# A change to a kernel

A Trainium2 kernel in Tile for eight cores. Each change is traced through the code before it is run; then its result is given, and at the end why.

## The inputs

From the reference program:

~~~python
kernel_name = 'mk_perceiver_d1_seqx_r4_394631'
~~~

The reference program's inputs, by name, type and shape, before any split over the cores:

~~~text
x: bfloat16 [128, 32, 256]
ctx_768: bfloat16 [128, 257, 192]
L0_xattn_Wq: bfloat16 [256, 512]
L0_xattn_Wk: bfloat16 [192, 512]
L0_xattn_Wv: bfloat16 [192, 512]
L0_xattn_Wo: bfloat16 [512, 256]
L0_xattn_bo: bfloat16 [256]
L0_attn_ln_g: bfloat16 [256]
L0_attn_ln_b: bfloat16 [256]
L0_attn_Wx: bfloat16 [256, 256]
L0_attn_Ww: bfloat16 [256, 256]
L0_attn_bw: bfloat16 [256]
L0_attn_Wk: bfloat16 [256, 256]
L0_attn_Wv: bfloat16 [256, 256]
L0_attn_Wr: bfloat16 [256, 256]
L0_attn_Wo: bfloat16 [256, 256]
L0_ffn_U1: bfloat16 [256, 64]
L0_ffn_V1: bfloat16 [64, 1024]
L0_ffn_b1: bfloat16 [1024]
L0_ffn_U2: bfloat16 [1024, 64]
L0_ffn_V2: bfloat16 [64, 256]
L0_ffn_b2: bfloat16 [256]
~~~

## The kernel

This version passes the check below.

~~~python
import numpy as np
import ml_dtypes
import concourse.bass as bass
from concourse import mybir
from concourse.libnrt import PhysicalAddress, get_dma_mask_from_physical, logical_to_physical_core_id
BF = mybir.dt.bfloat16
F32 = mybir.dt.float32
U32 = mybir.dt.uint32
AF = mybir.ActivationFunctionType
OP = mybir.AluOpType
EPS = 1e-5
LIM = 40.0
def input_shard_spec():
    s = ("core_a", "core_b", "hbm")
    return {"x": (s, None, None), "ctx_768": (s, None, None)}
def _consts():
    ident = np.eye(128)
    mr = np.zeros((128, 256))
    mk = np.zeros((128, 256))
    sel = np.zeros((128, 256))
    for b in range(4):
        o = 32 * b
        for i in range(16):
            t = 16 + i
            c = b * 16 + i
            mr[o + 16:o + t + 1, c] = -1
            sel[o + t, c] = -1
            mk[o + i + 1:o + 16, c] = -1
        for k in range(2):
            m = 8 + 16 * k
            for i in range(8):
                c = 64 + b * 16 + k * 8 + i
                mr[o + m:o + m + i + 1, c] = -1
                sel[o + m + i, c] = -1
                s = m - 8 + i
                mk[o + s + 1:o + m, c] = -1
        for t in range(32):
            m = (t // 8) * 8 + 4
            c = 128 + b * 32 + t
            sel[o + t, c] = -1
            if t >= m:
                mr[o + m:o + t + 1, c] = -1
                mk[o + m:o + t + 1, c] = 1
            else:
                mr[o + t + 1:o + m, c] = 1
                mk[o + t + 1:o + m, c] = -1
    big = np.concatenate([mr, mk, sel], axis=1)
    selz = np.zeros((128, 8, 64))
    maskl = np.zeros((128, 4, 32))
    maskv = np.zeros((128, 8))
    for h in range(8):
        selz[64, h] = 1
        for b in range(4):
            selz[96 + h * 4 + b, h] = 1
            maskl[96 + h * 4 + b, b] = 1
            for g in range(4):
                maskv[g * 32 + h * 4 + b, h] = 1
    maskk = np.zeros((128, 4, 8, 4))
    for t in range(4):
        for half in range(2):
            maskk[64 * half:64 * half + 64, t, 2 * t + half, :] = 1
    e0 = np.zeros((128, 128))
    e0[0] = 1
    allc = np.concatenate([ident, big, selz.reshape(128, 512), maskl.reshape(128, 128), maskv,
                           maskk.reshape(128, 128), e0], axis=1).astype(ml_dtypes.bfloat16)
    dm = np.zeros((128, 2, 32), np.float32)
    for b in range(4):
        for s in range(32):
            for t in range(s, (s // 8) * 8 + 8):
                dm[32 * b + s, :, t] = 1
    ind = np.zeros((128, 4, 2, 128))
    es = np.zeros((128, 4, 32))
    for p in range(128):
        h4, si = p // 32, p % 32
        es[p, :, si] = 1
        for b in range(4):
            for hh in range(2):
                ind[p, b, hh, 96 + (4 * hh + h4) * 4 + b] = 1
    safe = np.concatenate([ind.reshape(128, 1024), es.reshape(128, 128)], axis=1).astype(ml_dtypes.bfloat16)
    return allc, dm.reshape(128, 64), safe
def kernel(tc, ins, outs):
    nc = tc.nc
    out = outs[0]
    allc_np, dm_np, safe_np = _consts()
    allc_d = nc.inline_tensor(allc_np, name="allc_tbl")
    dm_d = nc.inline_tensor(dm_np, name="dm_tbl")
    safe_d = nc.inline_tensor(safe_np, name="safe_tbl")
    NCC = allc_np.shape[1]
    with tc.sbuf_pool(name="w", bufs=1) as wp, tc.sbuf_pool(name="a", bufs=2) as ap, \
            tc.psum_pool(name="ps", bufs=1) as pp:
        V, S, G, T = nc.vector, nc.scalar, nc.gpsimd, nc.tensor
        def W(shape, dt, name):
            return wp.tile(shape, dt, name=name)
        def MM(shape, dt, name, tag="ma"):
            return pp.tile(shape, dt, name=name, tag=tag, bufs=2)
        S.preload_act_table_set("natural_log_exp_and_others")
        x_sb = W([128, 4, 256], BF, "x_sb")
        xd = ins["x"][:, :, :].flatten_outer_dims().rearrange("(g p) d -> p g d", p=128)
        ident = W([128, 128], BF, "ident")
        wk = W([128, 2, 512], BF, "wk")
        wq = W([128, 2, 512], BF, "wq")
        nc.sync.dma_start(out=x_sb[:, 0], in_=xd[:, 0])
        nc.scalar.dma_start(out=ident[:], in_=allc_d[:, 0:128])
        nc.sync.dma_start(out=wq[:], in_=ins["L0_xattn_Wq"][:, :].rearrange("(k p) c -> p k c", p=128))
        nc.scalar.dma_start(out=wk[:, 0, :], in_=ins["L0_xattn_Wk"][0:128, :])
        nc.scalar.dma_start(out=wk[0:64, 1, :], in_=ins["L0_xattn_Wk"][128:192, :])
        ctx = W([128, 16, 2, 256], BF, "ctx")
        cd = ins["ctx_768"]
        q2 = W([128, 16, 8, 32], BF, "q2")
        cl = W([16, 256], BF, "cl")
        V.memset(cl[:, 192:256], 0.0)
        V.memset(wk[64:128, 1, :], 0.0)
        V.memset(ctx[:, 0:4, :, 192:256], 1.0)
        V.memset(q2[64:128, 0:4], 0.0)
        for b0 in range(4, 16, 4):
            G.memset(ctx[:, b0:b0 + 4, :, 192:256], 1.0)
        def load_ctx(g):
            n = 2 if g == 0 else 4
            for b in range(4 * g, 4 * g + 4, n):
                for j in range(2):
                    nc.sync.dma_start(out=ctx[:, b:b + n, j, 0:192],
                                      in_=cd[b:b + n, j:256:2, :].rearrange("b p d -> p b d"))
        load_ctx(0)
        nc.sync.dma_start(out=x_sb[:, 1:4], in_=xd[:, 1:4])
        nc.scalar.dma_start(out=cl[:, 0:192], in_=cd[:, 256, :])
        tb = W([128, 904], BF, "tb")
        nc.sync.dma_start(out=tb[:], in_=allc_d[:, 896:1800])
        klbd = W([128, 4, 4, 128], BF, "klbd")
        G.memset(klbd[:, :, :, 0:96], 0.0)
        wv1 = W([128, 512], BF, "wv1")
        nc.sync.dma_start(out=wv1[:], in_=ins["L0_xattn_Wv"][0:128, :])
        wv2 = W([128, 512], BF, "wv2")
        w2x = W([128, 4, 512], BF, "w2x")
        G.memset(wv2[64:128], 0.0)
        G.memset(w2x[64:96], 0.0)
        nc.sync.dma_start(out=wv2[0:64, :], in_=ins["L0_xattn_Wv"][128:192, :])
        nc.sync.dma_start(out=w2x[0:64], in_=ins["L0_xattn_Wv"][128:192, :].unsqueeze(1).to_broadcast([64, 4, 512]))
        wo = W([128, 4, 256], BF, "wo")
        nc.sync.dma_start(out=wo[:], in_=ins["L0_xattn_Wo"][:, :].rearrange("(t p) d -> p t d", p=128))
        bo = W([128, 256], BF, "bo")
        nc.sync.dma_start(out=bo[:], in_=ins["L0_xattn_bo"][:].partition_broadcast(128))
        load_ctx(1)
        ws = {}
        def load_ws(n):
            ws[n] = W([128, 2, 256], BF, "a" + n)
            nc.sync.dma_start(out=ws[n][:], in_=ins["L0_attn_" + n][:, :].rearrange("(k p) c -> p k c", p=128))
        for n in ("Wx", "Ww", "Wr"):
            load_ws(n)
        lng = W([128, 2], BF, "lng")
        lnb = W([128, 2], BF, "lnb")
        nc.sync.dma_start(out=lng[:], in_=ins["L0_attn_ln_g"][:].rearrange("(k p) -> p k", p=128))
        nc.sync.dma_start(out=lnb[:], in_=ins["L0_attn_ln_b"][:].rearrange("(k p) -> p k", p=128))
        bw = W([128, 256], BF, "bw")
        G.memset(bw[:], 0.0)
        nc.sync.dma_start(out=bw[0:1, :], in_=ins["L0_attn_bw"][:].unsqueeze(0))
        mm_ = W([128, 768], BF, "mm_")
        load_ws("Wk")
        load_ws("Wv")
        nc.sync.dma_start(out=mm_[:], in_=allc_d[:, 128:896])
        G.memset(q2[64:128, 4:16], 0.0)
        dm = W([128, 64], F32, "dm")
        nc.sync.dma_start(out=dm[:], in_=dm_d[:, :])
        load_ws("Wo")
        load_ctx(2)
        load_ctx(3)
        u1 = W([128, 2, 128], BF, "u1")
        v1 = W([65, 1024], BF, "v1")
        u2 = W([128, 8, 128], BF, "u2")
        v2 = W([65, 256], BF, "v2")
        PT = W([65, 4, 128], BF, "PT")
        QT = W([65, 4, 128], BF, "QT")
        def load_ffn():
            G.memset(u1[:], 0.0)
            G.memset(u2[:], 0.0)
            G.memset(PT[64:65], 1.0)
            G.memset(QT[64:65], 1.0)
            nc.gpsimd.dma_start(out=u1[:, :, 0:64], in_=ins["L0_ffn_U1"][:, :].rearrange("(k p) c -> p k c", p=128))
            nc.gpsimd.dma_start(out=v1[0:64, :], in_=ins["L0_ffn_V1"][:, :])
            nc.gpsimd.dma_start(out=v1[64:65, :], in_=ins["L0_ffn_b1"][:].unsqueeze(0))
            nc.gpsimd.dma_start(out=u2[:, :, 0:64], in_=ins["L0_ffn_U2"][:, :].rearrange("(k p) c -> p k c", p=128))
            nc.gpsimd.dma_start(out=v2[0:64, :], in_=ins["L0_ffn_V2"][:, :])
            nc.gpsimd.dma_start(out=v2[64:65, :], in_=ins["L0_ffn_b2"][:].unsqueeze(0))
        mrk = mm_[:, 0:512]
        msel = mm_[:, 512:768]
        selz = tb[:, 0:512].rearrange("p (h c) -> p h c", h=8)
        maskl = tb[:, 512:640]
        maskv = tb[:, 640:648]
        maskk = tb[:, 648:776].rearrange("p (t h b) -> p t h b", t=4, h=8)
        e0 = tb[:, 776:904]
        NB = 2
        K16 = [W([128, 2, 4, 32], BF, "K16_%d" % i) for i in range(NB)]
        K80 = [W([128, 2, 4, 32], BF, "K80_%d" % i) for i in range(NB)]
        K81 = [W([128, 2, 4, 32], BF, "K81_%d" % i) for i in range(NB)]
        Ac = [W([128, 2, 2, 32], BF, "Ac_%d" % i) for i in range(NB)]
        Abd = [W([128, 2, 2, 4, 32], BF, "Abd_%d" % i) for i in range(NB)]
        def rec_zero():
          for i in range(NB):
            for z in (K16[i], K80[i], K81[i], Ac[i], Abd[i]):
                G.memset(z[:], 0.0)
        mhalf = W([128, 1], F32, "mhalf")
        G.memset(mhalf[:], -0.5)
        def layernorm(src, dst, pre, fold2=False, pool=False):
            st = ap.tile([128, 6], F32, name=pre + "st")
            V.bn_stats(out=st[:], in_=src)
            mv = ap.tile([128, 2], F32, name=pre + "mv")
            V.bn_aggr(out=mv[:], in_=st[:])
            rs = ap.tile([128, 1], F32, name=pre + "rs")
            if pool:
                ve = ap.tile([128, 1], F32, name=pre + "ve")
                V.tensor_scalar(ve[:], mv[:, 1:2], EPS, None, OP.add)
                G.tensor_tensor(rs[:], ve[:], mhalf[:], OP.pow)
            else:
                lv = ap.tile([128, 1], F32, name=pre + "lv")
                vv = ap.tile([128, 1], F32, name=pre + "vv")
                if fold2:
                    V.tensor_scalar(vv[:], mv[:, 1:2], 1.0 + EPS, EPS * EPS, OP.mult, OP.add)
                else:
                    V.tensor_scalar(vv[:], mv[:, 1:2], EPS, None, OP.add)
                S.activation(lv[:], vv[:], AF.Ln)
                S.activation(rs[:], lv[:], AF.Exp, scale=-0.5)
            V.tensor_scalar(dst, src, mv[:, 0:1], rs[:], OP.subtract, OP.mult)
        qT = W([128, 4, 512], BF, "qT")
        q1 = W([128, 16, 8, 32], BF, "q1")
        wkT = W([128, 4, 256], BF, "wkT")
        def queries(g):
            xn = ap.tile([128, 256], BF, name="xn")
            layernorm(x_sb[:, g, :], xn[:], "l1")
            xnT_ps = MM([128, 2, 128], BF, "xnT_ps")
            for k in range(2):
                T.transpose(xnT_ps[:, k, :], xn[:, k * 128:(k + 1) * 128], ident[:])
            xnT = ap.tile([128, 2, 128], BF, name="xnT")
            V.tensor_copy(xnT[:], xnT_ps[:])
            if g == 0:
                wkT_ps = MM([128, 4, 2, 128], BF, "wkT_ps", tag="st")
                for t in range(4):
                    for k in range(2):
                        T.transpose(wkT_ps[:, t, k, :], wk[:, k, t * 128:(t + 1) * 128], ident[:])
                S.copy(wkT[:], wkT_ps[:].rearrange("p t k c -> p t (k c)"))
            q_ps = MM([128, 4, 128], F32, "q_ps")
            for t in range(4):
                for k in range(2):
                    T.matmul(q_ps[:, t, :], wq[:, k, t * 128:(t + 1) * 128], xnT[:, k, :], start=(k == 0), stop=(k == 1))
            qs = qT[:, :, g * 128:(g + 1) * 128]
            S.copy(qs, q_ps[:])
            if g == 0:
                pre["ct"] = ct_pair(0)
            for k in range(2):
                p1 = [MM([128, 4, 128], F32, "qp%d" % half) for half in range(2)]
                for t in range(4):
                    for half in range(2):
                        r = slice(64 * half, 64 * half + 64)
                        T.matmul(p1[half][:, t, :], wkT[r, t, k * 128:(k + 1) * 128], qs[r, t, :], start=True, stop=True)
                for half in range(2):
                    n = 128 if k == 0 else 64
                    o = (q1 if k == 0 else q2)[0:n, 4 * g:4 * g + 4, half:8:2, :].rearrange("p b t s -> p t b s")
                    i_ = p1[half][0:n].rearrange("p t (b s) -> p t b s", b=4)
                    e_ = (V.tensor_copy if half == 0 else S.copy)(o, i_)
                    if half == 0:
                        anchors["dve"] = e_
            if g == 0:
                pre["p"] = scores(0, pre["ct"][:, 0])
        clT = W([128, 2, 16], BF, "clT")
        def leftover():
            clT_ps = MM([128, 2, 16], BF, "clT_ps", tag="mr")
            for k in range(2):
                T.transpose(clT_ps[:, k, :], cl[:, k * 128:(k + 1) * 128], ident[0:16, 0:16])
            V.tensor_copy(clT[:], clT_ps[:])
            clTx = W([128, 2, 4, 8, 4], BF, "clTx")
            for k in range(2):
                V.tensor_copy(clTx[:, k], clT[:, k].rearrange("p (g b) -> p g b", g=4).unsqueeze(2).to_broadcast([128, 4, 8, 4]))
            kl_ps = MM([128, 4, 16], F32, "kl_ps", tag="mr")
            for t in range(4):
                for k in range(2):
                    T.matmul(kl_ps[:, t, :], wk[:, k, t * 128:(t + 1) * 128], clT[:, k, :], start=(k == 0), stop=(k == 1))
            kl = W([128, 4, 16], BF, "kl")
            V.tensor_copy(kl[:], kl_ps[:])
            for g in range(4):
                V.tensor_tensor(klbd[:, g, :, 96:128].rearrange("p t (h b) -> p t h b", h=8),
                                kl[:, :, 4 * g:4 * g + 4].unsqueeze(2).to_broadcast([128, 4, 8, 4]),
                                maskk, OP.mult)
            vl_ps = MM([128, 512], F32, "vl_ps", tag="mr")
            T.matmul(vl_ps[:], clTx[:, 0].rearrange("p g h b -> p (g h b)"), wv1[:], start=True, stop=False)
            T.matmul(vl_ps[:], clTx[:, 1].rearrange("p g h b -> p (g h b)"), wv2[:], start=False, stop=True)
            vl = W([128, 512], BF, "vl")
            V.tensor_tensor(vl[:].rearrange("p (h c) -> p h c", h=8), vl_ps[:].rearrange("p (h c) -> p h c", h=8),
                            maskv.unsqueeze(2).to_broadcast([128, 8, 64]), OP.mult)
            for g in range(4):
                nc.sync.dma_start(out=w2x[96:128, g, :], in_=vl[32 * g:32 * g + 32, :])
        lngf = W([128, 2], F32, "lngf")
        lnbf = W([128, 2], F32, "lnbf")
        wzr = W([128, 2, 512], BF, "wzr")
        xb = W([128, 4, 256], F32, "xb")
        def weights():
            G.tensor_copy(lngf[:], lng[:])
            G.tensor_copy(lnbf[:], lnb[:])
            wxT_ps = MM([128, 2, 2, 128], BF, "wxT_ps", tag="mr")
            for k in range(2):
                for m in range(2):
                    T.transpose(wxT_ps[:, m, k, :], ws["Wx"][:, k, m * 128:(m + 1) * 128], ident[:])
            wxT = W([128, 2, 256], BF, "wxT")
            V.tensor_copy(wxT[:], wxT_ps[:].rearrange("p m k c -> p m (k c)"))
            wxw_ps = MM([128, 2, 256], F32, "wxw_ps", tag="mr")
            for k in range(2):
                for m in range(2):
                    T.matmul(wxw_ps[:, k, :], wxT[:, m, k * 128:(k + 1) * 128], ws["Ww"][:, m, :], start=(m == 0), stop=(m == 1))
            V.tensor_copy(wzr[:, :, 0:256], wxw_ps[:])
            G.tensor_scalar(wzr[:, :, 256:512], ws["Wr"][:], -1.0, None, OP.mult)
        osb = W([128, 4, 256], BF, "osb")
        def left_scores(g, U2, safe=None):
            sl = MM([128, 128], F32, "sl")
            for t in range(4):
                T.matmul(sl[:], klbd[:, g, t, :], qT[:, t, g * 128:(g + 1) * 128], start=(t == 0),
                         stop=(t == 3 and safe is None))
            pl = ap.tile([128, 128], BF, name="pl")
            if safe is None:
                S.activation(pl[96:128], sl[96:128], AF.Exp, scale=0.125)
            else:
                for b in range(4):
                    for hh in range(2):
                        for i in range(2):
                            nmE = ap.tile([128, 128], BF, name="nmE")
                            V.tensor_scalar(nmE[:], safe[:, 1024:1152], nmx[:, b, hh, i:i + 1], None, OP.mult)
                            T.matmul(sl[:], safe[:, (b * 2 + hh) * 128:(b * 2 + hh + 1) * 128], nmE[:], start=False,
                                     stop=(b == 3 and hh == 1 and i == 1))
                slm = ap.tile([128, 128], F32, name="slm")
                V.tensor_tensor(slm[96:128], sl[96:128], maskl[96:128], OP.mult)
                S.activation(pl[96:128], slm[96:128], AF.Exp, scale=0.125)
            plm = ap.tile([128, 128], BF, name="plm")
            G.tensor_tensor(plm[96:128], pl[96:128], maskl[96:128], OP.mult)
            G.tensor_copy(U2[96:128], plm[96:128].unsqueeze(1).to_broadcast([32, 8, 128]))
        nmx = W([128, 4, 2, 2], F32, "nmx")
        acc = W([128, 512], F32, "acc")
        G.memset(acc[:], 0.0)
        ones = W([128, 128], BF, "ones")
        G.memset(ones[:], 1.0)
        def row_max(bb, ctT):
            dg = ap.tile([128, 2, 2, 256], BF, name="dg")
            V.memset(dg[:], 0.0)
            for hh in range(2):
                rm = MM([128, 264], F32, "rm", tag="mr")
                for k in range(2):
                    T.matmul(rm[:, 0:256], (q1 if k == 0 else q2)[:, bb, 4 * hh:4 * hh + 4].rearrange("p h s -> p (h s)"),
                             ctT[:, k, :], start=(k == 0), stop=(k == 1))
                for k in range(2):
                    T.matmul(rm[:, 256:257], (q1 if k == 0 else q2)[:, bb, 4 * hh:4 * hh + 4].rearrange("p h s -> p (h s)"),
                             clT[:, k, bb:bb + 1], start=(k == 0), stop=(k == 1))
                m = ap.tile([128, 1], F32, name="m")
                V.reduce_max(out=m[:], in_=rm[:, 0:257], axis=mybir.AxisListType.X)
                nm = nmx[:, bb % 4, hh]
                hi = ap.tile([128, 1], BF, name="hi")
                V.tensor_scalar(hi[:], m[:], -1.0, None, OP.mult)
                V.tensor_copy(nm[:, 0:1], hi[:])
                V.tensor_tensor(nm[:, 1:2], m[:], nm[:, 0:1], OP.add)
                V.tensor_scalar(nm[:, 1:2], nm[:, 1:2], -1.0, None, OP.mult)
                for i in range(2):
                    V.tensor_scalar(dg[:, hh, i, hh * 128:hh * 128 + 128], ident[:], nm[:, i:i + 1], None, OP.mult)
            return dg
        def ct_pair(bb):
            ct_ps = pp.tile([128, 2, 2, 256], BF, name="ct_ps", tag="ct", bufs=1)
            ctT2 = ap.tile([128, 2, 2, 256], BF, name="ctT2", bufs=3)
            for b2 in range(2):
                for j in range(2):
                    for k in range(2):
                        T.transpose(ct_ps[:, b2, k, j * 128:(j + 1) * 128],
                                    ctx[:, bb + b2, j, k * 128:(k + 1) * 128], ident[:])
            anchors["dve"] = V.tensor_copy(ctT2[:], ct_ps[:])
            return ctT2
        def scores(bb, ctT, safe=None):
            dg = None if safe is None else row_max(bb, ctT)
            st = pp.tile([128, 2, 256], F32, name="st", tag="st", bufs=2)
            for j in range(2):
                for k in range(2):
                    anchors["pe"] = T.matmul(st[:, j, :], ctT[:, k, j * 128:(j + 1) * 128],
                                             (q1 if k == 0 else q2)[:, bb].rearrange("p h s -> p (h s)"),
                                             start=(k == 0), stop=(k == 1 and safe is None))
                if safe is not None:
                    for i in range(4):
                        T.matmul(st[:, j, :], ones[:], dg[:, i // 2, i % 2, :], start=False, stop=(i == 3))
            pT = ap.tile([128, 2, 256], BF, name="pT", bufs=3)
            anchors["act"] = S.activation(pT[:], st[:], AF.Exp, scale=0.125)
            return pT
        anchors, pre = {}, {}
        def attention(g, hook=None, safe=None):
            if safe is None:
                G.tensor_tensor(xb[:, g, :], x_sb[:, g, :], bo[:], OP.add)
            U1 = ap.tile([128, 8, 128], BF, name="U1")
            U2 = ap.tile([128, 8, 128], BF, name="U2")
            for b in range(4):
                bb = 4 * g + b
                if b % 2 == 0:
                    ctT2 = pre.pop("ct", None) or ct_pair(bb)
                pT = pre.pop("p", None) or scores(bb, ctT2[:, b % 2], safe)
                u = pp.tile([128, 2, 256], F32, name="u", tag="u", bufs=1)
                for j in range(2):
                    T.matmul(u[:, 0, :], ctx[:, bb, j, 0:128], pT[:, j, :], start=(j == 0), stop=(j == 1))
                for j in range(2):
                    T.matmul(u[0:96, 1, :], ctx[:, bb, j, 128:224], pT[:, j, :], start=(j == 0), stop=(j == 1))
                V.tensor_copy(U1[:, :, b * 32:(b + 1) * 32], u[:, 0, :].rearrange("p (h s) -> p h s", h=8))
                S.copy(U2[0:96, :, b * 32:(b + 1) * 32], u[0:96, 1, :].rearrange("p (h s) -> p h s", h=8))
                if hook is not None:
                    hook(b)
                if b == (3 if g == 0 else 2) and safe is None:
                    left_scores(g, U2)
            if safe is not None:
                left_scores(g, U2, safe)
            o_ps = MM([128, 4, 128], F32, "o_ps")
            z_ps = MM([128, 4, 128], F32, "z_ps")
            for t in range(4):
                for half in range(2):
                    h = 2 * t + half
                    T.matmul(z_ps[64 * half:64 * half + 64, t, :], selz[:, h, :], U2[:, h, :], start=True, stop=True)
            for t in range(4):
                for half in range(2):
                    h = 2 * t + half
                    o = o_ps[64 * half:64 * half + 64, t, :]
                    T.matmul(o, wv1[:, h * 64:(h + 1) * 64], U1[:, h, :], start=True, stop=False)
                    T.matmul(o, w2x[:, g, h * 64:(h + 1) * 64], U2[:, h, :], start=False, stop=True)
            rz = ap.tile([128, 4, 128], F32, name="rz")
            lz = ap.tile([128, 4, 128], F32, name="lz")
            S.activation(lz[:], z_ps[:], AF.Ln)
            S.activation(rz[:], lz[:], AF.Exp, scale=-1.0)
            if safe is None:
                lc = ap.tile([128, 512], F32, name="lc")
                lzf = lz[:].rearrange("p t c -> p (t c)")
                G.tensor_scalar(lc[:], lzf, LIM, -LIM, OP.min, OP.max)
                G.tensor_tensor(lc[:], lc[:], lzf, OP.subtract)
                G.tensor_tensor(lc[:], lc[:], lc[:], OP.mult)
                G.tensor_tensor(acc[:], acc[:], lc[:], OP.add)
            oT = ap.tile([128, 4, 128], BF, name="oT")
            V.tensor_tensor(oT[:], o_ps[:], rz[:], OP.mult)
            y_ps = MM([128, 256], F32, "y_ps")
            for t in range(4):
                T.matmul(y_ps[:], oT[:, t, :], wo[:, t, :], start=(t == 0), stop=(t == 3))
            x1 = ap.tile([128, 256], F32, name="x1", bufs=4)
            V.tensor_tensor(x1[:], y_ps[:], xb[:, g, :], OP.add)
            return x1
        def recurrence(g, x1, hook=None):
            i = g % NB
            tag = "mr" if g < 3 else "ma"
            xn2 = ap.tile([128, 256], BF, name="xn2")
            layernorm(x1[:], xn2[:], "l2", fold2=True)
            t_ps = MM([128, 2, 128], BF, "t_ps", tag=tag)
            for k in range(2):
                T.transpose(t_ps[:, k, :], xn2[:, k * 128:(k + 1) * 128], ident[:])
            xT = ap.tile([128, 2, 128], BF, name="xT")
            for k in range(2):
                V.tensor_scalar(xT[:, k, :], t_ps[:, k, :], lngf[:, k:k + 1], lnbf[:, k:k + 1], OP.mult, OP.add)
            zr_ps = MM([128, 512], F32, "zr_ps", tag=tag)
            for k in range(2):
                T.matmul(zr_ps[:], xT[:, k, :], wzr[:, k, :], start=(k == 0), stop=False)
            T.matmul(zr_ps[:, 0:256], e0, bw[:], start=False, stop=True)
            ee = ap.tile([128, 512], F32, name="ee")
            S.activation(ee[:], zr_ps[:], AF.Exp)
            lw = ap.tile([128, 512], BF, name="lw")
            S.activation(lw[:], ee[:], AF.Ln, bias=1.0)
            ll = ap.tile([128, 512], BF, name="ll")
            V.tensor_scalar(ll[:], lw[:], 20.0, None, OP.min)
            kv_ps = MM([128, 512], F32, "kv_ps", tag=tag)
            for c in range(2):
                for k in range(2):
                    T.matmul(kv_ps[:, c * 128:(c + 1) * 128], ws["Wk"][:, k, c * 128:(c + 1) * 128], xT[:, k, :],
                             start=(k == 0), stop=(k == 1))
            for k in range(2):
                T.matmul(kv_ps[:, 256:512], xT[:, k, :], ws["Wv"][:, k, :], start=(k == 0), stop=(k == 1))
            kv = ap.tile([128, 512], BF, name="kv")
            S.copy(kv[:], kv_ps[:])
            v = kv[:, 256:512]
            RE = ap.tile([128, 2, 512], BF, name="RE")
            for c in range(2):
                ex = MM([128, 512], F32, "ex", tag=tag)
                T.matmul(ex[:], ll[:, c * 128:(c + 1) * 128], mrk, start=True, stop=False)
                T.matmul(ex[:, 0:256], ll[:, 256 + c * 128:256 + (c + 1) * 128], msel, start=False, stop=True)
                last = S.activation(RE[:, c, :], ex[:], AF.Exp)
            if hook is not None:
                hook(last)
            R = RE[:, :, 0:256]
            kk = kv[:, 0:256].rearrange("p (c b s) -> p c b s", c=2, b=4)
            Kd = ap.tile([128, 2, 4, 32], BF, name="Kd")
            e8 = RE[:, :, 320:384].rearrange("p c (b k s) -> p c b k s", b=4, k=2)
            V.tensor_tensor(K16[i][:, :, :, 0:16], kk[:, :, :, 0:16],
                            RE[:, :, 256:320].rearrange("p c (b s) -> p c b s", b=4), OP.mult)
            V.tensor_tensor(K80[i][:, :, :, 0:8], kk[:, :, :, 0:8], e8[:, :, :, 0, :], OP.mult)
            V.tensor_tensor(K81[i][:, :, :, 16:24], kk[:, :, :, 16:24], e8[:, :, :, 1, :], OP.mult)
            V.tensor_tensor(Kd[:], kk, RE[:, :, 384:512].rearrange("p c (b s) -> p c b s", b=4), OP.mult)
            At = [MM([128, 2, 2, 32], F32, "At%d" % half, tag=tag) for half in range(2)]
            for b in range(4):
                for c in range(2):
                    for half in range(2):
                        r = slice(64 * half, 64 * half + 64)
                        od = At[half][32 * b:32 * b + 32, 0, c, :]
                        dd = At[half][32 * b:32 * b + 32, 1, c, :]
                        T.matmul(od[:, 16:32], K16[i][r, c, b, :], R[r, c, b * 16:b * 16 + 16], start=True, stop=False,
                                 tile_position=(64 * half, 32 * b), skip_group_check=True)
                        T.matmul(od[:, 24:32], K81[i][r, c, b, :], R[r, c, 64 + b * 16 + 8:64 + b * 16 + 16], start=False,
                                 stop=True, tile_position=(64 * half, 32 * b), skip_group_check=True)
                        T.matmul(od[:, 8:16], K80[i][r, c, b, :], R[r, c, 64 + b * 16:64 + b * 16 + 8], start=True, stop=True,
                                 tile_position=(64 * half, 32 * b), skip_group_check=True)
                        T.matmul(dd, Kd[r, c, b, :], R[r, c, 128 + b * 32:128 + b * 32 + 32], start=True, stop=True,
                                 tile_position=(64 * half, 32 * b), skip_group_check=True)
            for half in range(2):
                V.tensor_copy(Ac[i][:, half, :, 8:32], At[half][:, 0, :, 8:32])
                V.copy_predicated(Ac[i][:, half], dm[:].bitcast(U32).rearrange("p (c t) -> p c t", c=2), At[half][:, 1])
            for b in range(4):
                q = slice(32 * b, 32 * b + 32)
                V.tensor_copy(Abd[i][q, :, :, b, :], Ac[i][q])
            g_ps = MM([128, 2, 128], F32, "g_ps", tag=tag)
            for c in range(2):
                for half in range(2):
                    h = 2 * c + half
                    T.matmul(g_ps[64 * half:64 * half + 64, c, :], v[:, h * 64:(h + 1) * 64],
                             Abd[i][:, half, c].rearrange("p b t -> p (b t)"), start=True, stop=True)
            gT = ap.tile([128, 2, 128], BF, name="gT")
            (V.tensor_copy if g == 3 else S.copy)(gT[:], g_ps[:])
            y_ps = MM([128, 256], F32, "y2_ps", tag=tag)
            for c in range(2):
                T.matmul(y_ps[:], gT[:, c, :], ws["Wo"][:, c, :], start=(c == 0), stop=(c == 1))
            x2 = ap.tile([128, 256], F32, name="x2", bufs=4)
            V.tensor_tensor(x2[:], y_ps[:], x1[:], OP.add)
            return x2
        def norm3(g, x2):
            xn3 = ap.tile([128, 256], BF, name="xn3", bufs=4)
            layernorm(x2[:], xn3[:], "l3", pool=(g == 3))
            return xn3
        def rmsT(g, xn3, x3T):
            t_ps = MM([128, 2, 128], BF, "t3_ps", tag="st" if g == 2 else "mr" if g < 2 else "ma")
            for k in range(2):
                T.transpose(t_ps[:, k, :], xn3[:, k * 128:(k + 1) * 128], ident[:])
            V.tensor_copy(x3T[:, :, g * 128:(g + 1) * 128], t_ps[:])
        def ffn(g0, n, mid, x3T, tags=("u", "ct", "st", "st")):
            bufs = {"u": 1, "ct": 1}
            N = 128 * n
            F = 4 // n if n < 4 else 1
            p_ps = pp.tile([128, 512], F32, name="p_ps", tag=tags[0], bufs=bufs.get(tags[0], 2))
            for k in range(2):
                T.matmul(p_ps[:, 0:N], u1[:, k, :], x3T[:, k, g0 * 128:g0 * 128 + N], start=(k == 0), stop=(k == 1))
            PTf = PT[:, g0:g0 + n].rearrange("p g t -> p (g t)")
            V.tensor_copy(PTf[0:64, :], p_ps[0:64, 0:N])
            q_ps = pp.tile([128, 512], F32, name="fq_ps", tag=tags[1], bufs=bufs.get(tags[1], 2))
            for f0 in range(0, 8, F):
                h_ps = MM([128, F, N], F32, "h_ps", tag=tags[2])
                H = ap.tile([128, F, N], BF, name="H%d" % n, bufs=3)
                for f in range(F):
                    T.matmul(h_ps[:, f, :], v1[:, (f0 + f) * 128:(f0 + f + 1) * 128], PTf, start=True, stop=True)
                S.activation(H[:], h_ps[:], AF.Gelu_apprx_tanh)
                for f in range(F):
                    T.matmul(q_ps[:, 0:N], u2[:, f0 + f, :], H[:, f, :], start=(f0 + f == 0), stop=(f0 + f == 7))
            V.tensor_copy(QT[0:64, g0:g0 + n].rearrange("p g t -> p (g t)"), q_ps[0:64, 0:N])
            for g in range(g0, g0 + n):
                y_ps = MM([128, 256], F32, "y3_ps", tag=tags[3])
                T.matmul(y_ps[:], QT[:, g, :], v2[:], start=True, stop=True)
                V.tensor_tensor(osb[:, g, :], y_ps[:], mid[g][:], OP.add)
        x3T = W([128, 2, 512], BF, "x3T")
        od = out[:, :, :].flatten_outer_dims().rearrange("(r g p) f -> p g r f", r=8, g=4)
        with tc.block(schedule_with_timeline_sim=True):
            with tc.manual_schedule(engines={mybir.EngineType.PE, mybir.EngineType.Activation, mybir.EngineType.DVE}):
                queries(0)
            with tc.issue_after(anchors["pe"].ins), tc.issue_after(anchors["act"].ins), tc.issue_after(anchors["dve"].ins):
                mid, nrm, mark, x1s = [], {}, [], {}
                for g in range(4):
                    def hook(b, g=g):
                        if b == (3 if g == 0 else 1):
                            if g < 3:
                                queries(g + 1)
                            if g == 0:
                                leftover()
                            if g == 1:
                                load_ffn()
                        if (g, b) == (1, 0):
                            rec_zero()
                            weights()
                    order = ((), (0,), (1,), (2, 3))
                    x1s[g] = attention(g, hook)
                    for r in order[g]:
                        mid.append(recurrence(r, x1s[r], mark.append))
                        if r < 3:
                            nrm[r] = norm3(r, mid[r])
                            rmsT(r, nrm[r], x3T)
                nrm[3] = norm3(3, mid[3])
                rmsT(3, nrm[3], x3T)
                ffn(3, 1, mid, x3T, ("ma", "mr", "ma", "mr"))
                with tc.issue_after(mark[-1].ins):
                    ffn(0, 3, mid, x3T)
                okp = W([128, 1], F32, "okp")
                V.tensor_reduce(out=okp[:], in_=acc[:], op=OP.add, axis=mybir.AxisListType.X)
        every = W([128, 7, 1024], BF, "every")
        oks = W([128, 8], F32, "oks")
        okb = W([128, 8], BF, "okb")
        with tc.collective(replica_groups=[list(range(8))], shared_outs=[every[:], oks[:]], sems=5) as cc:
            cc.remote_dma_broadcast_einops(oks[:].unsqueeze(2), okp[:], remote_sem=cc.sems[4], repeat="R p f -> S p R f")
            cc.wait_inc(cc.sems[4], 16, acquire=[oks[:]])
            V.tensor_copy(okb[:], oks[:])
            for arm in tc.SwitchCoreId([mybir.EngineType.Pool, mybir.EngineType.SP], n=128):
                rank = arm.logical % 8
                base = arm.logical - rank
                phys = logical_to_physical_core_id(base)
                if rank:
                    pa = PhysicalAddress.from_phys(phys)
                    for g in range(4):
                        cc.remote_dma(every[:, rank - 1, g * 256:(g + 1) * 256], osb[:, g, :], remote_sem=cc.sems[g],
                                      pid=pa.pnc, routing_id=pa.rid,
                                      dma_engine_mask=get_dma_mask_from_physical(arm.pa.phys, phys))
                else:
                    cc.wait_entry_barrier(synchronizes=[every[:]])
                    for g in range(4):
                        inc = sum(bin(get_dma_mask_from_physical(logical_to_physical_core_id(base + r), phys)).count("1")
                                  for r in range(1, 8))
                        cc.wait_inc(cc.sems[g], inc, acquire=[every[:, :, g * 256:(g + 1) * 256]])
                        nc.sync.dma_start(out=od[:, g, 0], in_=osb[:, g, :])
                        nc.sync.dma_start(out=od[:, g, 1:8], in_=every[:, :, g * 256:(g + 1) * 256])
        ok_ps = MM([128, 8], F32, "ok_ps", tag="mr")
        T.matmul(ok_ps[:], ones[:], okb[:], start=True, stop=True)
        okm = W([128, 1], F32, "okm")
        V.tensor_reduce(out=okm[:], in_=ok_ps[:], op=OP.add, axis=mybir.AxisListType.X)
        bad = W([128, 1], mybir.dt.int32, "bad")
        V.tensor_scalar(bad[:], okm[:], 0.0, 0.5, OP.is_le, OP.is_lt)
        flag = nc.values_load(bad[0:1, 0:1], min_val=0, max_val=1)
        with tc.If(flag != 0, preferred_fallthrough_block=False):
            safe = W([128, 1152], BF, "safe")
            nc.sync.dma_start(out=safe[:], in_=safe_d[:, :])
            mid2 = []
            for g in range(4):
                x1 = attention(g, None, safe)
                mid2.append(recurrence(g, x1))
                rmsT(g, norm3(g, mid2[g]), x3T)
            ffn(0, 3, mid2, x3T)
            ffn(3, 1, mid2, x3T)
            all8 = W([128, 8, 1024], BF, "all8")
            with tc.collective(replica_groups=[list(range(8))], shared_outs=[all8[:]], sems=6) as cc:
                cc.remote_dma_broadcast_einops(all8[:], osb[:].rearrange("p g f -> p (g f)"), remote_sem=cc.sems[5],
                                               repeat="R p f -> S p R f")
                cc.wait_inc(cc.sems[5], 16, acquire=[all8[:]])
            for g in range(4):
                nc.sync.dma_start(out=od[:, g], in_=all8[:, :, g * 256:(g + 1) * 256])
~~~

## The check

Each version is built for the chip and then run in the instruction-level simulator with its race detector on. The run must end, and the outputs must be finite and agree with the reference within bounds. A version can fail by a data race, a semaphore race, a deadlock, NaN or inf, wrong values, a read of memory that it has not written, or a refusal by the build. The simulator fills memory that was never written with NaN and refuses most reads of bytes that still belong to an earlier tile. Tile gives a tile its slot at its first write; tiles of one tag take their slots in the order in which the code first writes them, while other ready work may be reordered; a deadlock over slots is found when the kernel is built.

## Change 1, to the kernel above

~~~diff
--- before.py
+++ after.py
@@ -522,7 +522,7 @@
             layernorm(x2[:], xn3[:], "l3", pool=(g == 3))
             return xn3
         def rmsT(g, xn3, x3T):
-            t_ps = MM([128, 2, 128], BF, "t3_ps", tag="st" if g == 2 else "mr" if g < 2 else "ma")
+            t_ps = MM([128, 2, 128], BF, "t3_ps", tag="st" if g < 3 else "ma")
             for k in range(2):
                 T.transpose(t_ps[:, k, :], xn3[:, k * 128:(k + 1) * 128], ident[:])
             V.tensor_copy(x3T[:, :, g * 128:(g + 1) * 128], t_ps[:])
@@ -558,23 +558,23 @@
                 mid, nrm, mark, x1s = [], {}, [], {}
                 for g in range(4):
                     def hook(b, g=g):
-                        if b == (3 if g == 0 else 1):
+                        if b == 3 and g == 0 or b == 1 and g > 0:
                             if g < 3:
                                 queries(g + 1)
-                            if g == 0:
-                                leftover()
                             if g == 1:
                                 load_ffn()
-                        if (g, b) == (1, 0):
+                        if b == 2 and g == 0:
+                            leftover()
+                        if (g, b) == (0, 3):
                             rec_zero()
                             weights()
-                    order = ((), (0,), (1,), (2, 3))
                     x1s[g] = attention(g, hook)
-                    for r in order[g]:
+                    for r in ((0,), (1,), (2,), (3,))[g]:
                         mid.append(recurrence(r, x1s[r], mark.append))
                         if r < 3:
                             nrm[r] = norm3(r, mid[r])
-                            rmsT(r, nrm[r], x3T)
+                for r in range(3):
+                    rmsT(r, nrm[r], x3T)
                 nrm[3] = norm3(3, mid[3])
                 rmsT(3, nrm[3], x3T)
                 ffn(3, 1, mid, x3T, ("ma", "mr", "ma", "mr"))
~~~

### Trace

1. The hunks, in order.
 - `rmsT`: the tag of `t3_ps` becomes "st" for g = 0, 1, 2 (0 and 1 used "mr"); g = 3 stays on "ma". This touches PSUM tags st and mr.
 - `hook`: the first condition is rewritten; `leftover()` moves from (0,3) to (0,2); `rec_zero()` and `weights()` move from (1,0) to (0,3). This touches `clT`, `klbd`, `vl`, `w2x`, `wzr`, `lngf`, `lnbf`, the `K16`…`Abd` buffers and tag mr.
 - Main loop: `order` goes away and `recurrence(g)` follows `attention(g)` directly; the call `rmsT(r, …)` for r = 0..2 leaves the loop and runs after it. This touches `x1`, `x2`, `xn3`, `x3T`, `mark`, and tags mr, ma, st.

2. Are the hook conditions still complete? `b == 3 and g == 0 or b == 1 and g > 0` fires at (0,3), (1,1), (2,1) and (3,1). The old form `b == (3 if g == 0 else 1)` fires at the same four. `queries(g + 1)` therefore runs at (0,3), (1,1), (2,1), producing `qT`, `q1`, `q2` for groups 1, 2, 3 before `attention(1..3)`. `load_ffn()` stays at (1,1), ahead of the first `ffn`. Inside (0,3), `queries(1)` comes first, then `rec_zero`, then `weights`. The name `order` is read nowhere else.

3. Are the inputs of `leftover` written at (0,2)? It reads `cl` (columns 192:256 by memset, the rest by DMA), `wk` (DMA plus memset of `wk[64:128, 1, :]`), `ident`, `maskk` and `maskv` from `tb`, `wv1`, and `wv2` (both halves). All those writes precede the block in program order, and Tile draws the dependencies from them. Its outputs that `attention(0)` reads are `klbd[:, g, :, 96:128]` and `w2x[96:128]`. The first reader is `left_scores(0, U2)`, called after `hook(3)` at b = 3, followed by the `w2x` matmul of `attention(0)`. Both come later than (0,2), and `klbd` columns 0:96 come from the early memset. This closes on program order.

4. Does `recurrence(0)` find its data, now that it precedes `attention(1)`? It reads `x1s[0]`, `ident`, `lngf`, `lnbf`, `wzr`, `e0`, `bw`, `mrk`, `msel`, `dm`, `ws["Wk"]`, `ws["Wv"]`, `ws["Wo"]` and the zeroed `K16_0` to `Abd_0`. The tables and weights are loaded before the block. At the old place (1,0), `weights` and `rec_zero` would now be too late, since `recurrence(0)` runs before `attention(1)`. The new place, `if (g, b) == (0, 3)`, is inside `attention(0)` and so precedes it. `wzr[:, :, 0:256]` comes from `wxw_ps` and 256:512 from the negated `Wr`, so all 512 columns are filled. Both parities i = 0, 1 are zeroed by one `rec_zero`.

5. Reuse of the parity buffers: recurrence 0, 1, 2, 3 use i = 0, 1, 0, 1. `K16`, `K80` and `K81` are rewritten only at the same columns, so the zero columns persist. `Ac` columns 0:8 stay zero apart from predicated lanes with a fixed mask, and `Abd` off-diagonal blocks are never written later. The tiles are single-slot, so recurrence 2 waits for the readers of recurrence 0 by the tracked accesses. Nothing changes in value.

6. Tag mr, two slots, in first-write order: `clT_ps`, `kl_ps`, `vl_ps`, then `wxT_ps`, `wxw_ps`, then for each of recurrence 0, 1, 2: `t_ps`, `zr_ps`, `kv_ps`, two `ex`, `At0`, `At1`, `g_ps`, `y2_ps`; then `fq_ps` and `y3_ps` of `ffn(3,1)`. At most two are needed together: `At0` and `At1` are both open, and both are copied out before `g_ps` is written. No mr tile is held across another function's mr tile. The removed `t3_ps` entries only shorten this list.

7. Tag st, two slots: `wkT_ps`, sixteen `st` tiles, `t3_ps` for 0, 1, 2, then `h_ps` and `y3_ps` of `ffn(0,3)`. Could `t3_ps` wait on something that itself waits for an st slot? `t3_ps(r)` needs `xn3(r)`, which needs `recurrence(r)`, which needs `attention(r)`, whose score tiles all come earlier in the list. Each `t3_ps` is released by `V.tensor_copy(x3T…)`. The bf16 tile has 512 bytes per partition, less than one bank. The two transposes overwrite disjoint columns 0:128 and 128:256 with unit step and even length, the form in which the Trainium skill's PSUM page says each element lands at its own address. No cycle appears.

8. Tag ma: `recurrence(3)` still uses "ma" after `attention(3)`, then `t3_ps(3)`, then `p_ps` and `h_ps` of `ffn(3,1)`. `z_ps`, `o_ps` and `y_ps` of `attention(3)` are consumed before it. In `queries`, `qp0` and `qp1` fill both slots and are evacuated before the next pair. `sl` at (0,3) follows `queries(1)` as before.

9. Long-lived SBUF tiles: `xn3` 0, 1, 2 now survive until after the loop and `xn3` 3 follows, four tiles against `bufs=4`. `x2` has four against `bufs=4`, all held for `mid[g]`. `x1` has four slots and is consumed sooner than before. `U1`, `U2`, `lz` and `ee` stay within one call. In the `If` arm the next tiles of these tags come after the main `ffn` calls in program order, so slots are free again. No tile grows.

10. `mark` and the ordering edge: `mark.append` receives the last Exp of recurrences 0, 1, 2, 3, so `mark[-1]` is that of recurrence 3, the same one as before. `issue_after(mark[-1].ins)` ties the ACT work of `ffn(0, 3, …)` behind it; the target is earlier in program order and depends on nothing in that `ffn`, so no loop closes. The outer anchors are taken after `queries(0)` and are unchanged.

11. Does `x3T` remain fully written? `rmsT(0..2)` writes columns 0:384, `rmsT(3)` writes 384:512, and both precede the `ffn` calls. `ffn(3,1)` reads 384:512 and `ffn(0,3)` reads 0:384. `mid` is appended in order 0, 1, 2, 3, matching `mid[g]`.

12. PSUM banks: st 2, ma 2, mr 2, ct 1, u 1 make eight, unchanged. The 64-row pairs `At0`/`At1` remain in separate tiles, hence separate banks; the Trainium skill's PSUM page says that different row tiles are not able to access the same bank at the same time. Accumulation groups and start flags are untouched.

13. The safe arm calls `rmsT(g, norm3(g, mid2[g]), x3T)`, with `t3_ps` now on st for g = 0, 1. There `attention(g, None, safe)` has finished its `st` tiles, and the next group's come after; in-order allocation closes it.

14. Weighing: the arithmetic is the same, only the order of groups moves. The riskiest new access is `recurrence(0)` reading `wzr` and the zeroed buffers ahead of `attention(1)`; it is closed by `if (g, b) == (0, 3)`, which calls `rec_zero()` and `weights()` earlier. The next is three `t3_ps` on st, closed by the fixed order in step 7. No fault was found, so the forecast is a pass.

Verdict before the run: it passes the check (chance of passing: 94 in 100).

### Result

The version passed the check.

## Why change 1 passed

A near version read memory that it had not written, or went out of bounds:

~~~text
concourse.bass_interp.WorkerFailure: Worker process crashed during simulation: 1 (exit code 1), 2 (exit code 1), 3 (exit code 1), 4 (exit code 1), 5 (exit code 1), 6 (exit code 1), 7 (exit code 1), 8 (exit code 1)
Worker 1 raised RuntimeError: Attempt to read data for sbuf tensor lngf_197 (id: 52) accessed memory that's uninitialized
(The other workers' errors are in this exception's `raised`, and on stderr.)
~~~

From that version to this one:

~~~diff
--- before.py
+++ after.py
@@ -523,5 +523,5 @@
             return xn3
         def rmsT(g, xn3, x3T):
-            t_ps = MM([128, 2, 128], BF, "t3_ps", tag="st" if g == 2 else "mr" if g < 2 else "ma")
+            t_ps = MM([128, 2, 128], BF, "t3_ps", tag="st" if g < 3 else "ma")
             for k in range(2):
                 T.transpose(t_ps[:, k, :], xn3[:, k * 128:(k + 1) * 128], ident[:])
@@ -559,21 +559,21 @@
                 for g in range(4):
                     def hook(b, g=g):
-                        if b == (3 if g == 0 else 1):
+                        if b == 3 and g == 0 or b == 1 and g > 0:
                             if g < 3:
                                 queries(g + 1)
-                            if g == 0:
-                                leftover()
                             if g == 1:
                                 load_ffn()
-                        if (g, b) == (1, 0):
+                        if b == 2 and g == 0:
+                            leftover()
+                        if (g, b) == (0, 3):
                             rec_zero()
                             weights()
-                    order = ((0,), (1,), (2,), (3,))
                     x1s[g] = attention(g, hook)
-                    for r in order[g]:
+                    for r in ((0,), (1,), (2,), (3,))[g]:
                         mid.append(recurrence(r, x1s[r], mark.append))
                         if r < 3:
                             nrm[r] = norm3(r, mid[r])
-                            rmsT(r, nrm[r], x3T)
+                for r in range(3):
+                    rmsT(r, nrm[r], x3T)
                 nrm[3] = norm3(3, mid[3])
                 rmsT(3, nrm[3], x3T)
~~~

The place most likely to break is `recurrence(0)`, which now runs right after `attention(0)` and so before anything in `attention(1)`. It reads `lngf` and `lnbf` in the `xT` scaling, `wzr` in the `zr_ps` matmuls, and the zeroed `K16`, `K80`, `K81`, `Ac`, `Abd`.

Those bytes are written by `weights()` and `rec_zero()`. The line that keeps the order right is `if (g, b) == (0, 3):`, which calls both inside `attention(0)`.

The near version also ran recurrence 0 after `attention(0)`, through `order = ((0,), (1,), (2,), (3,))`, but kept `if (g, b) == (1, 0):`. Its writers therefore came later in program order than the reader. Its message names `lngf`, which `G.tensor_copy(lngf[:], lng[:])` in `weights()` fills and `V.tensor_scalar(xT[:, k, :], …)` reads.

The rule comes from the code and the message: Tile draws a dependency from a read to writes traced before it, so a write traced later supplies nothing. In the kernel before the change, `order = ((), (0,), (1,), (2, 3))` put recurrence 0 after `attention(1)`, whose hook at (1, 0) had already called `weights()`.

The differing lines on `leftover()`, the "st" tag and the moved `rmsT` calls are not what the message names; their separate effect is not run.

On a chip. No chip run of this version is shown, and a pass in the simulator leaves that open.

The trace in hindsight. The forecast was right. Step 4 decided it: it states that at (1,0) `weights` and `rec_zero` "would now be too late", which is the near version's failure, and closes it by (0, 3).

Step 6's list is incomplete: `ok_ps`, also on mr, follows `y3_ps`, and the safe arm adds the `rm` tiles and its own recurrences 0 to 2. Its sentence "No mr tile is held across another function's mr tile" holds: `fq_ps` of `ffn(3,1)` takes tags[1] = "mr" and accumulates through the loop, but nothing else uses mr until that function's own `y3_ps`, written after `fq_ps` is copied out, so two slots suffice there.

Step 7's list covers the main path only, and there it is true; the safe arm's own st tiles come after it.

The pass settles the slot-order doubts of steps 6 to 9 for the build.

To carry over. When a consumer such as `recurrence(0)` is moved to an earlier loop trip, check that every helper filling its buffers, here `weights()` and `rec_zero()`, is called at an earlier point in the traced order.
